# A change to a kernel

A Trainium2 kernel in raw Bass. Each change is traced through the code before it is run; then its result is given, and at the end why.

## The inputs

From the reference program:

~~~python
kernel_name = 'mk_decoder_preln_d4_seqx_r8_1fc3be'
~~~

The reference program's inputs, by name, type and shape:

~~~text
x: float32 [4, 256, 256]
ctx_1024: float32 [4, 256, 128]
fside_BxS2xS2_0: float32 [4, 256, 256]
fside_BxSx2_0: float32 [4, 256, 2]
L0_attn_norm_w: float32 [256]
L0_attn_in_proj_w: float32 [6448, 256]
L0_attn_conv_w: float32 [3072, 4]
L0_attn_conv_b: float32 [3072]
L0_attn_dt_bias: float32 [48]
L0_attn_A_log: float32 [48]
L0_attn_D_param: float32 [48]
L0_attn_inner_norm_w: float32 [3072]
L0_attn_out_proj_w: float32 [256, 3072]
L0_attn_conv_state: float32 [1, 3072, 3]
L0_attn_ssm_state: float32 [1, 48, 128, 64]
L0_xattn_Wq: float32 [128, 128]
L0_xattn_bq: float32 [128]
L0_xattn_Wk: float32 [128, 128]
L0_xattn_bk: float32 [128]
L0_ffn_gate_w: float32 [256, 64]
L0_ffn_gate_proj: float32 [64, 256, 96]
L0_ffn_up_proj: float32 [64, 256, 96]
L0_ffn_down_proj: float32 [64, 96, 256]
L1_attn_Wq: float32 [256, 256]
L1_attn_bq: float32 [256]
L1_attn_Wk: float32 [256, 256]
L1_attn_bk: float32 [256]
L1_attn_Wv: float32 [256, 256]
L1_attn_bv: float32 [256]
L1_attn_Wo: float32 [256, 256]
L1_attn_bo: float32 [256]
L1_xattn_in_proj_w: float32 [256, 128]
L1_xattn_conv_w: float32 [256, 4]
L1_xattn_conv_b: float32 [256]
L1_xattn_x_proj_w: float32 [40, 256]
L1_xattn_dt_proj_w: float32 [256, 8]
L1_xattn_dt_proj_b: float32 [256]
L1_xattn_A_log: float32 [256, 16]
L1_xattn_D: float32 [256]
L1_ffn_weight: float32 [256, 256]
L1_ffn_bias: float32 [256]
L2_attn_Wq: float32 [256, 256]
L2_attn_Wk: float32 [64, 256]
L2_attn_Wv: float32 [64, 256]
L2_attn_Wo: float32 [256, 256]
L2_ffn_w_r: float32 [256]
L2_ffn_b_r: float32 []
L2_ffn_w1: float32 [256, 1024]
L2_ffn_b1: float32 [1024]
L2_ffn_w2: float32 [1024, 256]
L2_ffn_b2: float32 [256]
L3_attn_W_in: float32 [8224, 256]
L3_attn_W_out: float32 [256, 2048]
L3_attn_gamma: float32 [2048]
L3_attn_beta: float32 [2048]
L3_attn_D: float32 [32, 64]
L3_xattn_Wq: float32 [256, 256]
L3_xattn_Wkv: float32 [128, 512]
L3_xattn_Wout: float32 [256, 256]
L3_xattn_bout: float32 [256]
L3_ffn_wg: float32 [256, 8]
L3_ffn_w1: float32 [8, 128, 256]
L3_ffn_w2: float32 [8, 256, 128]
~~~

## The kernel

This version passes the check below. Parts that the changes do not touch are left out, as marked.

~~~python
from contextlib import ExitStack
import numpy as np
import concourse.bass as bass
from concourse import mybir
F32 = mybir.dt.float32
BF16 = mybir.dt.bfloat16
ALU = mybir.AluOpType
ACT = mybir.ActivationFunctionType
AX = mybir.AxisListType.X
P = 128
B = 4
S = 256
D = 256
KT = D // P
ST = S // P
NT = B * ST
CTX = 128
LN_EPS = 1e-5
NEG = -1e30
EXP_LN = "natural_log_exp_and_others"
# ... lines 21 to 24 left out
SEM_EARLY, SEM_LATE = 250, 251
class Stage:
# ... lines 27 to 30 left out
    def sem(self, *names):
        new = [self.nc.alloc_semaphore(f"{self.name}_{n}", num=SEM_BASE + len(self.sems) + i)
               for i, n in enumerate(names)]
        self.sems += new
        return new if len(new) > 1 else new[0]
    def sbuf(self, name, shape, dtype=F32):
        return self.stack.enter_context(self.nc.sbuf_tensor(f"{self.name}_{name}", shape, dtype))
    def psum(self, name, shape, dtype=F32):
        return self.stack.enter_context(self.nc.psum_tensor(f"{self.name}_{name}", shape, dtype))
    def block(self):
        return self.nc.Block()
    def __exit__(self, *exc):
        if exc[0] is None:
            self.nc.all_engine_barrier(sems_to_clear=range(SEM_BASE, SEM_BASE + max(1, len(self.sems))))
            for s in self.sems:
                self.nc.release_semaphore(s)
            self.stack.close()
        return False
def in_order(engine, sem):
    count = [0]
    def link(instruction):
        count[0] += 1
        instruction.then_inc(sem, 1)
        engine.wait_ge(sem, count[0])
        return instruction
    return link
def newton_rsqrt(nc, link, y, v, t):
    link(nc.vector.tensor_tensor(t, y, y, ALU.mult))
    link(nc.vector.tensor_tensor(t, t, v, ALU.mult))
# ... lines 60 to 65 stand in the diff
        mv = st.sbuf("mv", [P, NT, 2])
        var = st.sbuf("var", [P, NT])
        logv = st.sbuf("logv", [P, NT])
        rstd = st.sbuf("rstd", [P, NT])
        tmp = st.sbuf("tmp", [P, NT])
        pt = st.psum("pt", [P, B, KT, S])
        v_chain, var_ready, a_chain, rstd_ready, xn_ready, transposed, copied, added = st.sem(
            "v_chain", "var_ready", "a_chain", "rstd_ready", "xn_ready", "transposed", "copied", "added")
        loaded, w_in = st.sem("loaded", "w_in")
        if rms:
            norm_w = st.sbuf("norm_w", [P, KT])
        with st.block() as block:
            @block.sync
            def _(sp):
                if rms:
                    sp.dma_start(norm_w[:, :], g["in"]["norm_w"]).then_inc(loaded, 16)
                for to, of in loads:
                    sp.dma_start(to, of).then_inc(w_in, 16)
                if loads:
                    sp.wait_ge(w_in, 16 * len(loads))
                if early:
                    sp.wait_ge(*early)
            @block.vector
            def _(dve):
                link = in_order(dve, v_chain)
                def factors(src, turn, eps, raw):
                    for t in range(NT):
                        nc.vector.bn_stats(stats[:, t, :], src[:, t, :])
                    link(nc.vector.memset(tmp[:, :], 0.0))
                    for t in range(NT - 1):
                        nc.vector.bn_aggr(mv[:, t, :], stats[:, t, :])
                    link(nc.vector.bn_aggr(mv[:, NT - 1, :], stats[:, NT - 1, :]))
                    if raw:
                        link(nc.vector.tensor_tensor(tmp[:, :], mv[:, :, 0], mv[:, :, 0], ALU.mult))
                        link(nc.vector.tensor_tensor(tmp[:, :], tmp[:, :], mv[:, :, 1], ALU.add))
                        nc.vector.tensor_scalar(var[:, :], tmp[:, :], eps, None, ALU.add).then_inc(var_ready, 1)
                    else:
                        nc.vector.tensor_scalar(var[:, :], mv[:, :, 1], eps, None, ALU.add).then_inc(var_ready, 1)
                    dve.wait_ge(rstd_ready, turn)
                    newton_rsqrt(nc, link, rstd[:, :], var[:, :], tmp[:, :])
                factors(res, 1, LN_EPS, False)
                for t in range(NT):
                    nc.vector.tensor_scalar(xn[:, t, :], res[:, t, :], mv[:, t, 0:1], rstd[:, t:t + 1],
                                            ALU.subtract, ALU.mult).then_inc(xn_ready, 1)
                if rms:
                    dve.wait_ge(xn_ready, NT)
                    factors(xn, 2, LN_EPS, True)
                    for t in range(NT):
                        dve.wait_ge(added, t + 1)
                        nc.vector.tensor_scalar(xn[:, t, :], xn[:, t, :], rstd[:, t:t + 1], None,
                                                ALU.mult).then_inc(xn_ready, 1)
                for b in range(B):
                    dve.wait_ge(transposed, b + 1)
                    if rms:
                        dve.wait_ge(loaded, 16)
                        for k in range(KT):
                            nc.vector.tensor_scalar(xT[:, k, b, :], pt[:, b, k, :], norm_w[:, k:k + 1], None,
                                                    ALU.mult)
                    elif b % 2 == 0:
                        nc.vector.tensor_copy(xT[:, :, b, :], pt[:, b, :, :])
            @block.scalar
            def _(act):
                nc.scalar.preload_act_table_set(EXP_LN)
                for turn in range(1, 2 + rms):
                    for to in ones_in[:1] if turn == 1 else ones_in[1:]:
                        n, groups = to.shape[0], to.shape[1]
                        nc.scalar.copy(to, g["ones"][0:n, None, :].broadcast_to([n, groups, S]))
                    act.wait_ge(var_ready, turn)
                    nc.scalar.activation(logv[:, :], var[:, :], ACT.Ln).then_inc(a_chain, 1)
                    act.wait_ge(a_chain, turn)
                    nc.scalar.activation(rstd[:, :], logv[:, :], ACT.Exp, scale=-0.5).then_inc(rstd_ready, 1)
                if not rms:
                    for b in range(1, B, 2):
                        act.wait_ge(transposed, b + 1)
                        nc.scalar.copy(xT[:, :, b, :], pt[:, b, :, :])
            @block.gpsimd
            def _(pool):
                if rms:
                    for t in range(NT):
                        pool.wait_ge(xn_ready, t + 1)
                        nc.gpsimd.tensor_tensor(res[:, t, :], res[:, t, :], xn[:, t, :], ALU.add).then_inc(added, 1)
            @block.tensor
# ... lines 148 to 153 stand in the diff
                                                       xn[:, ST * b + t, k * P:(k + 1) * P], g["ident"][:, :])
                    last.then_inc(transposed, 1)
L0_H, L0_HD, L0_N, L0_CONV = 48, 64, 128, 4
L0_I = L0_H * L0_HD
HQ = 16
L0_J = L0_I // P
L0_G = 4
L0_HQ = L0_H // L0_G
def mamba2(nc, g):
    I = g["in"]
    with Stage(nc, "l0w") as wst:
        w_in = wst.sbuf("w_in", [P, KT, 2 * L0_I + 2 * L0_N + L0_H])
        w_out = wst.sbuf("w_out", [P, L0_J, D])
        h0 = wst.sbuf("h0", [P, L0_I])
        chan = wst.sbuf("chan", [P, L0_J, 10])
        heads = wst.sbuf("heads", [L0_H, 2])
        pick = wst.sbuf("pick", [102, P], BF16)
        rowsL = wst.sbuf("rowsL", [102, 2, L0_HQ, S], BF16)
        rowsR = wst.sbuf("rowsR", [102, 2, L0_HQ, S], BF16)
        normalize(nc, g, [(heads[:, :], I["l0_heads"]), (w_in[:, :, :], I["l0_w_in"]), (chan[:, :, :], I["l0_chan"]),
                          (pick[:, :], I["l0_pick"])],
                  rms=True, ones_in=[rows[:, slot, :, :] for slot in range(2) for rows in (rowsL, rowsR)])
        mamba2_stream(nc, g, w_in, w_out, h0, chan, heads, pick, rowsL, rowsR)
def mamba2_stream(nc, g, w_in, w_out, h0, chan, heads, pick, rowsL, rowsR):
    res, xT, xn, ident, identb, maskT = g["res"], g["xT"], g["xn"], g["ident"], g["identb"], g["maskT"]
    I = g["in"]
    SC = S + P
    XC, BC, CC, DT = L0_I, 2 * L0_I, 2 * L0_I + L0_N, 2 * L0_I + 2 * L0_N
# ... lines 182 to 211 left out
    with Stage(nc, "l0") as st:
# ... lines 213 to 232 left out
        dt, bT, hc = xn[0:L0_H, 0:6, :], xn[:, 6, :], xn[:, 7, :]
        px = st.psum("px", [P, 512])
        pz = st.psum("pz", [P, 512])
        pt = st.psum("pt", [P, 512])
        pd = st.psum("pd", [P, 2, 512])
        ph = st.psum("ph", [P, 512])
        py = st.psum("py", [P, 512])
        po = st.psum("po", [P, 512])
        (h0_in, w_out_in, rows, pool_chain, neg_exp, neg_done) = st.sem(
            "h0_in", "w_out_in", "rows", "pool_chain", "neg_exp", "neg_done")
        (x_proj, ident_done, edge_done, tap_done, th_done, xf_done, pt_written, pt_read, pd_done, ph_done,
         dec_done, ec_done, gg_done, hc_done, xd_done, py_done, y_done, sq_done, sum_done, z_done, thz_done,
         sz_done, yg_done, out_done, sg_done) = st.sem(
# ... lines 246 to 248 left out
        (dt_act, dt_dve, split_done, ms_done, log_done, guess, v_chain, res_done) = st.sem(
            "dt_act", "dt_dve", "split_done", "ms_done", "log_done", "guess", "v_chain", "res_done")
        EDGE = 7
        with st.block() as block:
# ... lines 253 to 268 left out
            def _(pe):
# ... lines 270 to 272 left out
                def project(out, c0, w, b):
                    for k in range(KT):
                        last = nc.tensor.matmul(out, w_in[:, k, c0:c0 + w], xT[:, k, b, :],
                                                start=(k == 0), stop=(k == KT - 1))
                    return last
                for n in range(FIRST, END):
# ... lines 279 to 283 left out
                    if has(u):
# ... lines 285 to 287 left out
                        for t in range(ST):
                            last = nc.tensor.transpose(pt[:, t * P:(t + 1) * P], xf[:, u % RX, t * P:(t + 1) * P],
                                                       ident[:, :])
# ... lines 291 to 305 left out
                        two = slice(64 * (j % 2), 64 * (j % 2) + 35)
# ... lines 307 to 317 left out
                    if has(u):
# ... lines 319 to 322 left out
                        for e in range(2):
                            half = slice(e * L0_HD, (e + 1) * L0_HD)
                            nc.tensor.matmul(py[half, 0:S], xtok[:, u % 2, 0, half], gg[:, e, 0:S],
                                             start=True, stop=False)
                        for e in range(2):
                            half = slice(e * L0_HD, (e + 1) * L0_HD)
                            last = nc.tensor.matmul(py[half, P:S], xtok[:, u % 2, 1, half], gg[:, e, S:SC],
# ... lines 330 to 350 left out
                    if b is not None:
                        if 3 in ks:
                            project(pt[0:L0_H, S:2 * S], DT, L0_H, b).then_inc(pt_written, 1)
                        if 8 in ks:
                            project(pt[:, S:2 * S], BC, L0_N, b).then_inc(pt_written, 1)
                        if 10 in ks:
                            project(pt[:, S:2 * S], CC, L0_N, b).then_inc(pt_written, 1)
                        if 12 in ks:
                            nc.tensor.matmul(pt[:, S:2 * S], bT[:, 0:P], cT[:, b % 2, :],
                                             start=True, stop=True).then_inc(pt_written, 1)
                        if 14 in ks:
                            nc.tensor.matmul(pt[:, S:S + P], bT[:, P:S], cT[:, b % 2, P:S],
                                             start=True, stop=True).then_inc(pt_written, 1)
                    b, k = norm_step(n)
                    if b is not None and k == 4:
                        pe.wait_ge(sum_done, (b + 1) * (L0_J - 1))
                        for t in range(ST):
                            last = nc.tensor.matmul(pt[:, S + t:S + t + 1], ssum[:, b % 2, t * P:(t + 1) * P],
# ... lines 369 to 371 left out
            def _(act):
                nc.scalar.activation(neg_a[:, :], heads[:, 1:2], ACT.Exp).then_inc(neg_exp, 1)
                for n in range(FIRST, END):
# ... lines 375 to 380 left out
                    if has(n):
# ... lines 382 to 386 left out
                        nc.scalar.activation(acc[:, n % RA, :], px[:, 0:S], ACT.Identity,
                                             bias=chan[:, n % L0_J, 4:5], scale=chan[:, n % L0_J, 3:4]
                                             ).then_inc(ident_done, 1)
                    u = n - 1
                    if has(u):
# ... lines 392 to 394 left out
                        nc.scalar.activation(sg[:, u % 2, :], th[:, :], ACT.Identity, bias=1.0).then_inc(sg_done, 1)
                    u = n - 2
                    if has(u):
# ... lines 398 to 400 left out
                        nc.scalar.copy(xtok[:, u % 2, :, :], pt[:, 0:S].rearrange("p (t c) -> p t c", t=ST)
# ... lines 402 to 406 left out
                        nc.scalar.activation(dec[:, u % 2, :, :], pd[:, :, 0:SC], ACT.Exp).then_inc(dec_done, 1)
                        act.wait_ge(ph_done, u + 1)
                        nc.scalar.activation(ec[:, u % 2, :], ph[:, 0:S], ACT.Exp).then_inc(ec_done, 1)
# ... lines 410 to 425 left out
                    if has(u):
# ... lines 427 to 429 left out
                        nc.scalar.activation(thz[:, u % 2, :], pz[:, 0:S], ACT.Tanh, scale=0.5).then_inc(thz_done, 1)
# ... lines 431 to 434 left out
                    if b is not None:
                        if 3 in ks:
                            if b >= 1:
                                act.wait_ge(split_done, b)
                            nc.scalar.activation(dt[:, 0, :], pt[0:L0_H, S:2 * S], ACT.Identity,
                                                 bias=heads[:, 0:1]).then_inc(pt_read, 1)
# ... lines 441 to 443 left out
                        if 5 in ks:
                            act.wait_ge(dt_act, 3 * b + 1)
                            nc.scalar.activation(dt[:, 2, :], dt[:, 1, :], ACT.Exp, scale=-1.0).then_inc(dt_act, 1)
                        if 8 in ks:
                            nc.scalar.copy(bT[:, :], pt[:, S:2 * S]).then_inc(pt_read, 1)
                        if 10 in ks:
                            if b >= 2:
                                act.wait_ge(ph_done, (b - 1) * L0_J)
                            nc.scalar.copy(cT[:, b % 2, :], pt[:, S:2 * S]).then_inc(pt_read, 1)
                        if 12 in ks:
                            if b >= 2:
                                act.wait_ge(gg_done, (b - 1) * L0_J)
                            nc.scalar.copy(m3[:, b % 2, 0:S], pt[:, S:2 * S]).then_inc(pt_read, 1)
                        if 14 in ks:
                            nc.scalar.copy(m3[:, b % 2, S:SC], pt[:, S:S + P]).then_inc(pt_read, 1)
                    if bn is not None and kn == 4:
                        nc.scalar.copy(small[:, 0, :], pt[:, S:S + ST]).then_inc(pt_read, 1)
                    if (b is not None and 6 in ks) or (bn is not None and kn == 6):
                        nc.scalar.preload_act_table_set(EXP_LN)
                        if b is not None:
                            act.wait_ge(dt_act, 3 * b + 2)
                            nc.scalar.activation(dt[:, 3, :], dt[:, 2, :], ACT.Ln, bias=1.0).then_inc(dt_act, 1)
                        if bn is not None:
                            act.wait_ge(ms_done, bn + 1)
                            nc.scalar.activation(small[:, 2, :], small[:, 1, :], ACT.Ln).then_inc(log_done, 1)
                            act.wait_ge(log_done, bn + 1)
                            nc.scalar.activation(small[:, 3, :], small[:, 2, :], ACT.Exp,
                                                 scale=-0.5).then_inc(guess, 1)
# ... lines 472 to 508 left out
            def _(dve):
# ... lines 510 to 520 left out
                for n in range(FIRST, END):
                    b, k = norm_step(n)
                    if b is not None and k == 7:
                        dve.wait_ge(guess, b + 1)
                        newton_rsqrt(nc, link, small[:, 3, :], small[:, 1, :], small[:, 4, :])
                        dve.wait_ge(out_done, (b + 1) * L0_J)
                        for t in range(ST):
                            nc.vector.scalar_tensor_tensor(
                                out=res4(res)[:, b, t, :], in0=po[:, t * D:(t + 1) * D], scalar=small[:, 3, t:t + 1],
                                in1=res4(res)[:, b, t, :], op0=ALU.mult, op1=ALU.add).then_inc(res_done, 1)
# ... lines 531 to 621 left out
    for _ in range(n):
# ... lines 623 to 633 left out
    at = 32 * (h % groups)
# ... lines 635 to 644 left out
        last = nc.tensor.matmul(out.rearrange("p (n c) -> p n c", c=P)[:, 0:3:2, :], identb[:, :],
                                maskT[:, None, :].broadcast_to([P, 2, P]), start=False, stop=True)
    return last
def context_mix(nc, g):
    res, xT, I = g["res"], g["xT"], g["in"]
    with Stage(nc, "l0xw") as wst:
        w = wst.sbuf("w", [CTX, 2, CTX])
        bias = wst.sbuf("bias", [CTX, 2])
        normalize(nc, g, [(w[:, :, :], I["l0x_w"]), (bias[:, :], I["l0x_b"]), (g["ctxT"][:, :, :], I["ctxT"])])
        with Stage(nc, "l0x") as st:
# ... lines 655 to 662 left out
            proj, qk_done, energy, max_done, att_done, v_chain, scaled, transp, attT_done, mixed, added = st.sem(
                "proj", "qk_done", "energy", "max_done", "att_done", "v_chain", "scaled", "transp", "attT_done",
                "mixed", "added")
            with st.block() as block:
                @block.tensor
                def _(pe):
                    for b in range(B + 1):
# ... lines 670 to 683 left out
                        if b >= 1:
                            i = b - 1
                            pe.wait_ge(scaled, KT * (i + 1))
# ... lines 687 to 702 left out
                def _(act):
                    for b in range(B + 1):
                        if b < B:
# ... lines 706 to 708 left out
                            for n in range(2):
                                last = nc.scalar.activation(qk[:, b % 2, n, :], pp[:, b % 2, n, :], ACT.Identity,
                                                            bias=bias[:, n:n + 1])
                            last.then_inc(qk_done, 1)
                        if b >= 1:
# ... lines 714 to 716 left out
                            nc.scalar.copy(attT[:, (b - 1) % 2, :, :], pT[:, (b - 1) % 2, :, :]).then_inc(attT_done, 1)
                        if b < B:
# ... lines 719 to 721 left out
                            for n in range(KT):
                                nc.scalar.activation(att[:, b % 2, n, :], pE[:, b % 2, n, :], ACT.Exp,
                                                     bias=small[:, b % 2, 0, n:n + 1],
                                                     accum_out=small[:, b % 2, 1, n:n + 1]).then_inc(att_done, 1)
                @block.vector
                def _(dve):
                    link = in_order(dve, v_chain)
                    for b in range(B + 1):
                        if b < B:
# ... lines 731 to 733 left out
                            for n in range(KT):
                                dve.wait_ge(att_done, KT * b + n + 1)
                                link(nc.vector.reciprocal(small[:, b % 2, 2, n:n + 1], small[:, b % 2, 1, n:n + 1]))
                                nc.vector.tensor_scalar(att[:, b % 2, n, :], att[:, b % 2, n, :],
                                                        small[:, b % 2, 2, n:n + 1], None, ALU.mult).then_inc(scaled, 1)
# ... lines 739 to 744 left out
def mixture(nc, g):
    res, xT, I = g["res"], g["xT"], g["in"]
    TOK = B * S
    with Stage(nc, "moe") as wst:
# ... lines 749 to 752 left out
        with Stage(nc, "moer") as st:
# ... lines 754 to 759 left out
            loaded, logits, v_chain, shifted, exp_done = st.sem("loaded", "logits", "v_chain", "shifted", "exp_done")
            with st.block() as block:
                @block.sync
                def _(sp):
                    sp.dma_start(gate[:, :, :], I["moe_gate"]).then_inc(loaded, 16)
                @block.tensor
                def _(pe):
                    pe.wait_ge(loaded, 16)
                    for t in range(NT):
                        for k in range(KT):
                            last = nc.tensor.matmul(pl[:, t, :], xT[:, k, t // ST, (t % ST) * P:(t % ST + 1) * P],
                                                    gate[:, k, :], start=(k == 0), stop=(k == KT - 1))
                    last.then_inc(logits, 1)
                @block.scalar
                def _(act):
                    nc.scalar.copy(xb[:, :, :], xT[:, :, :, :].rearrange("p k b s -> p k (b s)"))
                    act.wait_ge(shifted, 1)
                    nc.scalar.activation(prob[:, :, :], rest[:, :, :], ACT.Exp).then_inc(exp_done, 1)
                @block.gpsimd
                def _(pool):
                    nc.gpsimd.memset(acc[:, :, :], 0.0)
                @block.vector
                def _(dve):
# ... lines 783 to 787 left out
                    nc.vector.tensor_tensor(rest[:, :, :], pl[:, :, :], across(small[:, 0, :, None]),
                                            ALU.subtract).then_inc(shifted, 1)
# ... lines 790 to 806 left out
        with nc.Fori(0, MOE_E // MOE_UNROLL) as turn, Stage(nc, "moee") as st:
            R, U = MOE_RING, MOE_UNROLL
# ... lines 809 to 829 left out
            loads = st.sem(*[f"loaded{r}" for r in range(R)])
            (cast, wt_ready, g_done, u_done, g_read, u_read, exp_done, one_plus, ln_done, inv_done, gated, h_done,
             o_done, o_act, o_dve, used) = st.sem(
                "cast", "wt_ready", "g_done", "u_done", "g_read", "u_read", "exp_done", "one_plus", "ln_done",
                "inv_done", "gated", "h_done", "o_done", "o_act", "o_dve", "used")
            with st.block() as block:
                @block.sync
                def _(sp):
                    for e in range(U):
                        if e >= R:
                            sp.wait_ge(cast, e - R + 1)
                        sp.dma_start(wf[:, e % R, :, :], I["moe_up"][turn * U + e]).then_inc(loads[e % R], 16)
                        sp.dma_start(df[:, e % R, :], I["moe_down"][turn * U + e]).then_inc(loads[e % R], 16)
                @block.gpsimd
                def _(pool):
                    def cast_weights(e):
                        pool.wait_ge(loads[e % R], 32 * (e // R + 1))
# ... lines 847 to 890 left out
                def _(act):
                    nc.scalar.preload_act_table_set(EXP_LN)
                    for e in range(U + LAG):
                        if e < U:
# ... lines 895 to 900 left out
                            nc.scalar.activation(ex[:, e % 4, :], gb[:, e % 4, :], ACT.Exp,
                                                 scale=-1.0).then_inc(exp_done, 1)
# ... lines 903 to 910 left out
                        if 1 <= e <= U:
# ... lines 912 to 915 left out
                            nc.scalar.activation(lx[:, i % 2, :], ex[:, i % 4, :], ACT.Ln).then_inc(ln_done, 1)
                            act.wait_ge(ln_done, i + 1)
                            nc.scalar.activation(ex[:, i % 4, :], lx[:, i % 2, :], ACT.Exp,
                                                 scale=-1.0).then_inc(inv_done, 1)
# ... lines 920 to 959 left out
                def _(dve):
                    nc.vector.tensor_copy(accb[:, :, :], acc[:, :, :]).then_inc(rounded, 1)
                    dve.wait_ge(rounded, 1)
                    nc.vector.tensor_tensor(res[:, :, :], res[:, :, :], accb[:, :, :], ALU.add)
# ... lines 964 to 977 left out
def project_heads(nc, g, name, items, v, stacks):
# ... lines 979 to 982 left out
    with Stage(nc, name) as st:
# ... lines 984 to 995 left out
        with st.block() as block:
# ... lines 997 to 1019 left out
            def _(act):
# ... lines 1021 to 1027 left out
                else:
                    for u, ((w, ws, bias, tables, src, out), half) in enumerate(units):
# ... lines 1030 to 1035 left out
                        nc.scalar.activation(qf[0:width, u % 2, :], pm[0:width, u % 2, :], ACT.Identity,
                                             bias=0.0 if bias is None else bias).then_inc(taken, 1)
# ... lines 1038 to 1043 left out
            def _(pool):
                nc.gpsimd.memset(vaug[:, :, :, hd:hd + 1], 1.0)
# ... lines 1046 to 1078 left out
            def _(sp):
                for u, ((w, ws, bias, tables, src, out), half) in enumerate(units):
                    width = w.shape[2]
                    sp.wait_ge(split_done, u + 1)
                    for e in range(2):
                        sp.dma_start(out[:, 2 * half + e, :, :].rearrange("n w t -> w n t"),
                                     parts[0:width, u % 2, :, e * S:(e + 1) * S]).then_inc(sent[u % 2], 16)
                sp.wait_ge(sent[0], 32 * ((len(units) + 1) // 2))
                sp.wait_ge(sent[1], 32 * (len(units) // 2))
# ... lines 1088 to 1090 left out
def attend(nc, g, name, H, HD, NKV, causal, scale, qparts, kparts, stacks, vaug, w_out, b_out):
    res, ident, identb = g["res"], g["ident"], g["identb"]
# ... lines 1093 to 1104 left out
    with Stage(nc, name) as st:
# ... lines 1106 to 1136 left out
        with st.block() as block:
# ... lines 1138 to 1157 left out
            def _(pool):
                nc.gpsimd.memset(vb[:, :, :, :, HD + 1:], 0.0)
                for u in range(B):
                    if u >= 2:
                        pool.wait_ge(used, (u - 1) * NQ)
                    nc.gpsimd.tensor_copy(vb[:, u % 2, :, :, 0:HD + 1], vaug[:, u * ST:(u + 1) * ST, :, :]
                                          ).then_inc(v_in, 1)
# ... lines 1165 to 1257 left out
            def _(act):
# ... lines 1259 to 1261 left out
                for i in STEPS:
                    at = i - LAG
                    if 0 <= at < N:
# ... lines 1265 to 1267 left out
                        if causal:
                            nc.scalar.activation(ex[:, at % XR, 0, :], pS[:, at % 2, 0, :], ACT.Exp, scale=scale)
                            nc.scalar.activation(ex[:, at % XR, 1, P:S], pS[:, at % 2, 1, P:S], ACT.Exp,
                                                 scale=scale).then_inc(exp_done, 1)
                        else:
                            nc.scalar.activation(ex[:, at % XR, :, :], pS[:, at % 2, :, :], ACT.Exp,
                                                 scale=scale).then_inc(exp_done, 1)
# ... lines 1275 to 1356 left out
def causal_attention(nc, g):
    I, xT = g["in"], g["xT"]
    H, HD = 16, 16
    src = xT[:, :, :, :].rearrange("p k b s -> p k (b s)")
    with Stage(nc, "l1") as st:
        w = st.sbuf("w", [P, KT, 4, D])
        bias = st.sbuf("bias", [P, 2, KT])
# ... lines 1364 to 1372 left out
def rotary_attention(nc, g):
    I, xT = g["in"], g["xT"]
    H, HD, NKV = 32, 8, 8
# ... lines 1376 to 1391 left out
def positional_cross(nc, g):
    I, xT = g["in"], g["xT"]
    H, HD = 32, 8
# ... lines 1395 to 1419 left out
def axial_tables(nc, g, rope):
    I = g["in"]
# ... lines 1422 to 1429 left out
            def _(sp):
                sp.dma_start(pos[:, :], I["l3x_pos"]).then_inc(loaded, 16)
                sp.dma_start(meta[:, :], I["l3x_meta"]).then_inc(loaded, 16)
# ... lines 1433 to 1454 left out
            def _(act):
                for n in range(2):
                    act.wait_ge(ready, n + 1)
                    nc.scalar.activation(rope[:, n, :], rope[:, n, :], ACT.Sin).then_inc(sine, 1)
# ... lines 1459 to 1461 left out
def mamba1(nc, g):
    res, xn, I = g["res"], g["xn"], g["in"]
    with Stage(nc, "m1w") as wst:
        w_in = wst.sbuf("w_in", [CTX, M1_E])
# ... lines 1466 to 1475 left out
                def _(act):
                    nc.scalar.activation(a[:, :, :], a[:, :, :], ACT.Exp).then_inc(exp_done, 1)
                @block.vector
                def _(dve):
                    dve.wait_ge(exp_done, 1)
                    nc.vector.tensor_scalar(a[:, :, :], a[:, :, :], -1.0, None, ALU.mult)
# ... lines 1482 to 1485 left out
        with Stage(nc, "m1a") as st:
# ... lines 1487 to 1495 left out
            with st.block() as block:
# ... lines 1497 to 1518 left out
                def _(pool):
                    nc.gpsimd.memset(raw[:, :, :, 0:M1_C - 1], 0.0).then_inc(zeroed, 1)
                @block.scalar
                def _(act):
# ... lines 1523 to 1535 left out
                    for n in range(M1_ET):
# ... lines 1537 to 1542 left out
                        nc.scalar.activation(soft[:, 2, n, :], soft[:, 1, n, :], ACT.Exp,
                                             scale=-1.0).then_inc(a_chain, 1)
                        act.wait_ge(a_chain, 3 * n + 3)
                        nc.scalar.activation(soft[:, 3, n, :], soft[:, 2, n, :], ACT.Ln,
                                             bias=1.0).then_inc(soft_done, 1)
# ... lines 1548 to 1577 left out
                def _(sp):
                    sp.wait_ge(xd_done, 1)
                    sp.dma_start(g["bc_rows"][:, :], xd[M1_R:, :]).then_inc(sent, 16)
                    sp.wait_ge(sent, 16)
        with Stage(nc, "m1b") as st:
            CH, NCH, R = M1_CH, M1_N // M1_CH, 3
# ... lines 1584 to 1591 left out
            pt = st.psum("pt", [P, 2, ST, D])
# ... lines 1593 to 1599 left out
                def _(sp):
                    for b in range(B):
                        if b >= 2:
                            sp.wait_ge(hc_done, (b - 1) * U)
                        sp.dma_start(bc[:, b % 2, :, :], g["bc_rows"][None, :, b * S:(b + 1) * S]
                                     .broadcast_to([P, 2 * M1_N, S])).then_inc(bc_in[b], 16)
                @block.scalar
                def _(act):
                    act.wait_ge(zeroed, 1)
                    for i, (b, n, c) in enumerate(units):
                        if i >= R:
                            act.wait_ge(scanned, i - R + 1)
                        for q in range(CH):
                            last = nc.scalar.activation(dA[:, i % R, q, 1:S], delta[:, n, b * S + 1:(b + 1) * S],
                                                        ACT.Exp, scale=a[:, n, c * CH + q:c * CH + q + 1])
                        last.then_inc(decays, 1)
                @block.gpsimd
                def _(pool):
                    nc.gpsimd.memset(dA[:, :, :, 0:1], 0.0).then_inc(zeroed, 1)
                    for i, (b, n, c) in enumerate(units):
                        if n == 0 and c == 0:
                            pool.wait_ge(bc_in[b], 16)
                        if i >= R:
                            pool.wait_ge(scanned, i - R + 1)
                        nc.gpsimd.tensor_tensor(dBu[:, i % R, :, :],
                                                du[:, n, None, b * S:(b + 1) * S].broadcast_to([P, CH, S]),
                                                bc[:, b % 2, c * CH:(c + 1) * CH, :], ALU.mult).then_inc(inputs, 1)
# ... lines 1627 to 1675 left out
                            last = nc.tensor.matmul(py[:, b % 2, n, :], g["ident"][:, :], hc[:, i % R, q, :],
                                                    start=(c == 0 and q == 0), stop=(c == NCH - 1 and q == CH - 1))
# ... lines 1678 to 1681 left out
def ternary(nc, g):
    res, xT, I = g["res"], g["xT"], g["in"]
    with Stage(nc, "l1fw") as wst:
        w = wst.sbuf("w", [P, KT, D])
        bias = wst.sbuf("bias", [P, D])
        normalize(nc, g, [(w[:, :, :], I["l1f_w"]), (bias[:, :], I["l1f_b"])])
        with Stage(nc, "l1f") as st:
# ... lines 1689 to 1692 left out
            pt = st.psum("pt", [P, KT, 512])
# ... lines 1694 to 1716 left out
                def _(pool):
                    for t in range(NT):
                        nc.gpsimd.tensor_tensor(res[:, t, :], res[:, t, :], bias[:, :], ALU.add).then_inc(added, 1)
# ... lines 1720 to 1738 left out
def half_tokens(nc, g, behind=(), behind_in=None):
    res, xT, I = g["res"], g["xT"], g["in"]
# ... lines 1741 to 1747 left out
        before = wst.sbuf("before", [P, ST, S])
# ... lines 1749 to 1768 left out
                def _(sp):
                    sp.wait_ge(score_row, 1)
                    sp.dma_start(g["score_row"].rearrange("a (t p) -> (a t) p", p=P), by_tile[:, :]).then_inc(sent, 16)
                    sp.wait_ge(sent, 16)
                    sp.dma_start(row[:, :], g["score_row"].broadcast_to([P, TOK])).then_inc(row_in, 16)
# ... lines 1774 to 1784 left out
                            nc.tensor.transpose(po[0:NT, 0, 0:P], score[:, :], g["ident"][:, :]).then_inc(turned, 1)
# ... lines 1786 to 1802 left out
                def _(act):
                    for to, of in behind:
                        act.dma_start(to, of).then_inc(behind_in, 16)
                    for u in range(2 * MOD_FT):
                        f, half = u // 2, u % 2
                        act.wait_ge(up, u + 1)
                        nc.scalar.activation(hT[:, f, half * HALF:(half + 1) * HALF], ph[:, u % 4, :],
                                             ACT.Gelu_apprx_tanh, bias=b1[:, f:f + 1]).then_inc(h_done, 1)
# ... lines 1811 to 1840 left out
    res, xT, I = g["res"], g["xT"], g["in"]
# ... lines 1842 to 1845 left out
        earlier = wst.sbuf("earlier", [P, TOP_E, TOP_E])
# ... lines 1847 to 1893 left out
                def _(act):
                    act.wait_ge(shifted, 1)
                    nc.scalar.activation(gs[:, :, :], gs[:, :, :], ACT.Exp).then_inc(exp_done, 1)
                    for e in range(TOP_E):
                        for half in range(2):
                            act.wait_ge(up, 2 * e + half + 1)
                            if e >= 2:
                                act.wait_ge(down, 4 * (e - 1))
                            nc.scalar.activation(hT[:, e % 2, half * HALF:(half + 1) * HALF], ph[:, half, :],
                                                 ACT.Relu).then_inc(h_done, 1)
# ... lines 1904 to 1942 left out
PAIR = 2
def quant_linear(nc, g, name, G, xT, wT, kt, out, table_next, add_to=None):
# ... lines 1945 to 1956 left out
        pt = st.psum("pt", [P, G4 * max(kt * P, 128)])
# ... lines 1958 to 1966 left out
            def _(act):
                act.wait_ge(ratio, 1)
                nc.scalar.activation(sm[:, 1, :], sm[:, 0, :], ACT.Ln).then_inc(a_chain, 1)
                act.wait_ge(a_chain, 1)
                nc.scalar.activation(sm[:, 2, :], sm[:, 1, :], ACT.Exp, scale=0.5).then_inc(guess, 1)
                nc.scalar.preload_act_table_set(table_next)
                act.wait_ge(wrow_ps, 1)
                nc.scalar.copy(wrow[:, :, :], pw[:, :, :]).then_inc(wrow_done, 1)
                act.wait_ge(q_turned, 1)
                nc.scalar.copy(qT[:, :, :, :, :].rearrange("p e k n c -> p (e k n c)"), pq[:, :]).then_inc(qT_done, 1)
# ... lines 1977 to 2038 left out
                        last = nc.tensor.matmul(pw[:, e, n * P:(n + 1) * P], wbc[:, e, n, :], g["ident"][:, :],
                                                start=True, stop=True)
# ... lines 2041 to 2058 left out
    res, xT, I = g["res"], g["xT"], g["in"]
# ... lines 2060 to 2075 left out
                    def _(act):
                        nc.scalar.activation(sig[:, :, :], h[:, :, 0:EXP_I], ACT.Sigmoid).then_inc(sig_done, 1)
                        nc.scalar.preload_act_table_set(EXP_LN)
                    @block.vector
                    def _(dve):
                        link = in_order(dve, v_chain)
                        dve.wait_ge(sig_done, 1)
                        link(nc.vector.tensor_tensor(sig[:, :, :], sig[:, :, :], h[:, :, 0:EXP_I], ALU.mult))
                        nc.vector.tensor_tensor(sig[:, :, :], sig[:, :, :], h[:, :, EXP_I:2 * EXP_I],
                                                ALU.mult).then_inc(a_done, 1)
                        dve.wait_ge(turned, 1)
                        nc.vector.tensor_copy(aT[:, :, 0, :].rearrange("p (n e) s -> p n e s", e=PAIR)[:, turn],
                                              pt[:, :, :])
                    @block.tensor
                    def _(pe):
                        pe.wait_ge(a_done, 1)
                        for e in range(PAIR):
                            for t in range(ST):
                                last = nc.tensor.transpose(pt[:, e, t * P:(t + 1) * P], sig[:, e * ST + t, :],
                                                           g["ident"][:, :])
                        last.then_inc(turned, 1)
# ... lines 2097 to 2103 left out
def mamba3(nc, g, before=None):
    I = g["in"]
    with Stage(nc, "l3w") as wst:
        w_in = wst.sbuf("w_in", [P, KT, 4 * L3_I + L3_H])
# ... lines 2108 to 2133 left out
    ident, identb, maskT = g["ident"], g["identb"], g["maskT"]
    w_in, chan, rowsL, rowsR = m["w_in"], m["chan"], m["rowsL"], m["rowsR"]
# ... lines 2136 to 2151 left out
        py = st.psum("py", [P, 512])
# ... lines 2153 to 2232 left out
            def _(pool):
                for j in range(L3_J):
                    pool.wait_ge(ys_done, j + 1)
                    nc.gpsimd.tensor_tensor(yz[:, j, :], ys[:, j % 2, :], sz[:, j % 2, :],
                                            ALU.mult).then_inc(yz_done, 1)
# ... lines 2238 to 2274 left out
    res, xT = g["res"], g["xT"]
    w_in, w_out, gw, rowsL, rowsR = m["w_in"], m["w_out"], m["gw"], m["rowsL"], m["rowsR"]
# ... lines 2277 to 2297 left out
            def _(pool):
                if start is not None:
                    nc.gpsimd.tensor_copy(xin[:, :, :], xT[:, :, start, :]).then_inc(x_in, 1)
# ... lines 2301 to 2390 left out
            def _(sp):
                if start is not None:
                    sp.wait_ge(split_done, 1)
                    for q in range(L3_G):
                        for n in range(3):
                            at = 32 * q + n
                            of = slice(q, L3_H, L3_G)
                            sp.dma_start(rowsR[at:at + 1, :, :], cs[of, n, :]).then_inc(rows, 16)
                            sp.dma_start(rowsL[at + 3:at + 4, :, :], cs[of, 3 + n, :]).then_inc(rows, 16)
                    sp.wait_ge(rows, 16 * 6 * L3_G)
# ... lines 2401 to 2411 left out
        at = np.arange(heads * hd).reshape(heads // n, n, hd)
# ... lines 2413 to 2496 left out
            def _(sp):
                sp.dma_start(g["ctxT"][:, :, :], g["in"]["ctxT"]).then_inc(loaded, 16)
                sp.wait_ge(loaded, 16)
def build(nc, I, out, stages=range(12)):
    ctx = ExitStack()
    g = {"in": I}
    def sbuf(name, shape, dtype=F32):
        return ctx.enter_context(nc.sbuf_tensor(name, shape, dtype))
# ... lines 2505 to 2520 left out
                def _(dve):
                    nc.vector.memset(g["ones"][:, :], 1.0)
                @block.sync
                def _(sp):
                    sp.dma_start(res[:, :, :], I["x"].rearrange("b (t p) d -> p (b t) d", p=P)).then_inc(loaded, 16)
                    sp.dma_start(g["ident"][:, :], I["ident"]).then_inc(loaded, 16)
                    sp.dma_start(g["identb"][:, :], I["identb"]).then_inc(loaded, 16)
                    sp.dma_start(g["maskT"][:, :], I["maskT"]).then_inc(loaded, 16)
                    sp.dma_start(g["mask"][:, :], I["mask"]).then_inc(loaded, 16)
                    sp.wait_ge(loaded, 16 * 5)
# ... lines 2531 to 2544 left out
                def _(sp):
                    sp.dma_start(out.rearrange("b (t p) d -> p (b t) d", p=P), res[:, :, :]).then_inc(stored, 16)
                    sp.wait_ge(stored, 16)
def kernel(**inputs):
# ... lines 2549 to 2552 left out
    I = {name: nc.dram_tensor(f"in_{name}", a.shape, mybir.dt.from_np(a.dtype), kind="ExternalInput").ap()
# ... lines 2554 to 2558 left out
~~~

## The check

Each version is built for the chip and then run in the instruction-level simulator with its race detector on. The run must end, and the outputs must be finite and agree with the reference within bounds. A version can fail by a data race, a semaphore race, a deadlock, NaN or inf, wrong values, a read of memory that it has not written, or a refusal by the build. The simulator fills memory that was never written with NaN and refuses most reads of bytes that still belong to an earlier tile. The race detector takes semaphore waits and drains, with what follows from them, as order. Queue order serves between TensorE's matmuls and transposes, except in the row-tile case below; on another engine it does not order a compute instruction's write after an earlier compute instruction's read, whatever the distance. It also counts as data races, when nothing orders them, two engines on one PSUM bank and 32-partition quadrant, reads included; two matmuls from different row tiles of one tiling mode into one bank and quadrant; and two Pool instructions in which different Q7 cores both read or both write the same 16 partitions, the cores being counted from each operand's start partition. A wait on an engine's compute instruction covers its earlier compute instructions. Most reads of SBUF or PSUM bytes last written under another tensor's name are refused, padding included.

## Change 1, to the kernel above

~~~diff
--- before.py
+++ after.py
@@ -60,6 +60,8 @@
     link(nc.vector.tensor_scalar(t, t, -0.5, 1.5, ALU.mult, ALU.add))
     link(nc.vector.tensor_tensor(y, y, t, ALU.mult))
 def normalize(nc, g, loads=(), rms=False, early=None, ones_in=()):
+    if not rms:
+        return normalize_by_halves(nc, g, loads, early)
     res, xn, xT = g["res"], g["xn"], g["xT"]
     with Stage(nc, f"ln{g['stage']}") as st:
         stats = st.sbuf("stats", [P, NT, 6])
@@ -148,6 +150,128 @@
             def _(pe):
                 for b in range(B):
                     pe.wait_ge(xn_ready, NT * rms + ST * (b + 1))
+                    for k in range(KT):
+                        for t in range(ST):
+                            last = nc.tensor.transpose(pt[:, b, k, t * P:(t + 1) * P],
+                                                       xn[:, ST * b + t, k * P:(k + 1) * P], g["ident"][:, :])
+                    last.then_inc(transposed, 1)
+def normalize_by_halves(nc, g, loads, early):
+    res, xn, xT = g["res"], g["xn"], g["xT"]
+    H = NT // 2
+    with Stage(nc, f"ln{g['stage']}") as st:
+        stats = st.sbuf("stats", [P, NT, 6])
+        mv = st.sbuf("mv", [P, NT, 2])
+        y = st.sbuf("y", [P, 2, NT])
+        w = st.sbuf("w", [P, 2, NT])
+        shift = st.sbuf("shift", [P, NT])
+        var = st.sbuf("var", [P, NT])
+        logv = st.sbuf("logv", [P, NT])
+        pt = st.psum("pt", [P, B, KT, 512])
+        stats_done, moments, root, half_root, refine, rstd, shifted, xn_v, xn_a, transposed, w_in, var_ready, log_done = st.sem(
+            "stats_done", "moments", "root", "half_root", "refine", "rstd", "shifted", "xn_v", "xn_a", "transposed",
+            "w_in", "var_ready", "log_done")
+        with st.block() as block:
+            @block.sync
+            def _(sp):
+                for to, of in loads:
+                    sp.dma_start(to, of).then_inc(w_in, 16)
+                if loads:
+                    sp.wait_ge(w_in, 16 * len(loads))
+                if early:
+                    sp.wait_ge(*early)
+            @block.vector
+            def _(dve):
+                def stat(t):
+                    nc.vector.bn_stats(stats[:, t, :], res[:, t, :]).then_inc(stats_done, 1)
+                def aggregate(t):
+                    dve.wait_ge(stats_done, t + 1)
+                    nc.vector.bn_aggr(mv[:, t, :], stats[:, t, :]).then_inc(moments, 1)
+                def half(h):
+                    return slice(h * H, (h + 1) * H)
+                def guess(h):
+                    dve.wait_ge(moments, (h + 1) * H)
+                    nc.vector.tensor_scalar(var[:, half(h)], mv[:, half(h), 1], LN_EPS, None,
+                                            ALU.add).then_inc(var_ready, 1)
+                def newton_a(h):
+                    dve.wait_ge(root, h + 1)
+                    nc.vector.scalar_tensor_tensor(out=w[:, 0, half(h)], in0=var[:, half(h)], scalar=1.0,
+                                                   in1=y[:, 0, half(h)], op0=ALU.mult, op1=ALU.mult
+                                                   ).then_inc(half_root, 1)
+                def newton_b(h):
+                    dve.wait_ge(half_root, h + 1)
+                    nc.vector.scalar_tensor_tensor(out=w[:, 1, half(h)], in0=w[:, 0, half(h)], scalar=-0.5,
+                                                   in1=y[:, 0, half(h)], op0=ALU.mult, op1=ALU.mult
+                                                   ).then_inc(refine, 1)
+                def newton_c(h):
+                    dve.wait_ge(refine, h + 1)
+                    nc.vector.scalar_tensor_tensor(out=y[:, 1, half(h)], in0=w[:, 1, half(h)], scalar=1.5,
+                                                   in1=y[:, 0, half(h)], op0=ALU.add, op1=ALU.mult
+                                                   ).then_inc(rstd, 1)
+                def shifts(h):
+                    dve.wait_ge(rstd, h + 1)
+                    nc.vector.scalar_tensor_tensor(out=shift[:, half(h)], in0=mv[:, half(h), 0], scalar=-1.0,
+                                                   in1=y[:, 1, half(h)], op0=ALU.mult, op1=ALU.mult
+                                                   ).then_inc(shifted, 1)
+                def scaled(t):
+                    nc.vector.tensor_scalar(xn[:, t, :], res[:, t, :], mv[:, t, 0:1], y[:, 1, t:t + 1],
+                                            ALU.subtract, ALU.mult).then_inc(xn_v, 1)
+                for t in range(H):
+                    stat(t)
+                stat(4)
+                for t in range(H):
+                    aggregate(t)
+                stat(5)
+                guess(0)
+                stat(6)
+                stat(7)
+                newton_a(0)
+                aggregate(4)
+                aggregate(5)
+                newton_b(0)
+                aggregate(6)
+                aggregate(7)
+                newton_c(0)
+                guess(1)
+                shifts(0)
+                scaled(0)
+                scaled(1)
+                newton_a(1)
+                newton_b(1)
+                newton_c(1)
+                shifts(1)
+                scaled(4)
+                scaled(5)
+                for b in range(0, B, 2):
+                    dve.wait_ge(transposed, b + 1)
+                    nc.vector.tensor_copy(xT[:, :, b, :], pt[:, b, :, 0:S])
+                dve.wait_ge(transposed, B)
+                nc.vector.tensor_copy(xT[:, 0, B - 1, :], pt[:, B - 1, 0, 0:S])
+            @block.scalar
+            def _(act):
+                nc.scalar.preload_act_table_set(EXP_LN)
+                for h in range(2):
+                    at = slice(h * H, (h + 1) * H)
+                    act.wait_ge(var_ready, h + 1)
+                    nc.scalar.activation(logv[:, at], var[:, at], ACT.Ln).then_inc(log_done, 1)
+                    act.wait_ge(log_done, h + 1)
+                    nc.scalar.activation(y[:, 0, at], logv[:, at], ACT.Exp, scale=-0.5).then_inc(root, 1)
+                for h in range(2):
+                    act.wait_ge(rstd, h + 1)
+                    act.wait_ge(shifted, h + 1)
+                    for t in (h * H + 2, h * H + 3):
+                        nc.scalar.activation(xn[:, t, :], res[:, t, :], ACT.Identity, bias=shift[:, t:t + 1],
+                                             scale=y[:, 1, t:t + 1]).then_inc(xn_a, 1)
+                act.wait_ge(transposed, 2)
+                nc.scalar.copy(xT[:, :, 1, :], pt[:, 1, :, 0:S])
+                act.wait_ge(transposed, B)
+                nc.scalar.copy(xT[:, 1, B - 1, :], pt[:, B - 1, 1, 0:S])
+            @block.tensor
+            def _(pe):
+                for b in range(B):
+                    if b % 2 == 0:
+                        pe.wait_ge(xn_v, b + 2)
+                    else:
+                        pe.wait_ge(xn_a, b + 1)
                     for k in range(KT):
                         for t in range(ST):
                             last = nc.tensor.transpose(pt[:, b, k, t * P:(t + 1) * P],
~~~

### Trace

1. The diff has two hunks. The first makes `normalize` return `normalize_by_halves(nc, g, loads, early)` when `rms` is false, so `ones_in` is not forwarded. The second closes the old tensor block and adds the new function: tiles `stats`, `mv`, `y`, `w`, `shift`, `var`, `logv`, a PSUM tile `pt [P, B, KT, 512]`, thirteen semaphores, a new DVE order in halves of four tiles, half of the scaling on ACT, and PE waits on `xn_v` and `xn_a`.

2. Hunk one: who loses ones? The only printed caller with `ones_in` is `mamba2`, which passes `rms=True` and stays on the old path. The old loop with `rms` false took only `ones_in[:1]`, so a non-rms caller could have had one such tile filled. The call in `mamba3` (lines 2108 to 2133) is left out; its `rowsL` and `rowsR` need their other rows from somewhere, but who fills them is not shown. The printed callers `context_mix` and `ternary` pass loads alone.

3. PSUM: 4*2*512*4 bytes = 16384 bytes per partition, the whole of PSUM, against 8 KiB before. Does a caller hold PSUM at that moment? `context_mix` and `ternary` open only SBUF tiles before the call, and each opens its inner Stage after it; `Stage.__exit__` closes the stack. The left-out callers cannot be seen. The tile itself fits exactly. SBUF goes from `var, logv, rstd, tmp` at 32 bytes each to 64+64+32+32+32 = 224 bytes, about 96 bytes of growth, so no sum is needed. Semaphores are thirteen against ten or so, fewer than stage `l0` allocates from the same base.

4. Statistics on DVE. Order: stat 0,1,2,3,4; aggregate 0..3; stat 5; guess(0); stat 6,7. `stats_done` counts in tile order, since stat is called 0..7. `aggregate(0)` waits 1, `aggregate(3)` waits 4, `aggregate(4)` waits 5, `aggregate(7)` waits 8; stat 7 was issued earlier, so the last wait can be met. Each read of `stats[:, t, :]` has its writer covered. `guess(0)` waits `moments` 4, which is aggregates 0..3; `guess(1)` waits 8, after aggregates 4..7 have been issued. `var` is therefore built from finished moments in both halves.

5. The Newton chain, half 0. ACT waits `var_ready` 1, does Ln into `logv[:, 0:4]`, waits `log_done` 1, and does Exp into `y[:, 0, 0:4]` with `root` 1. DVE `newton_a(0)` waits `root` 1 and reads `var` and `y0`. Is `var`, DVE's own earlier write, ordered? The Trainium skill's VectorE page says a same-engine read-after-write is not made safe by the automatic DRAIN after each op, and the race detector takes semaphore waits and drains as order, so a wait or an explicit drain is needed. `root` 1 follows from ACT having waited on `var_ready` 1, so the order holds transitively. `newton_b` waits `half_root`, `newton_c` waits `refine`, `shifts` waits `rstd`; all use h+1, and each has one increment per half from one engine.

6. Arithmetic: w0 = v*1*y; w1 = (w0*-0.5)*y = -0.5*v*y*y; y1 = (w1+1.5)*y. That equals the old `newton_rsqrt` result. `shift` = -mean*y1, and ACT gives res*y1 + shift = (res-mean)*y1, the same as DVE's subtract then multiply. Rounding differs only at fp32 level.

7. Could write-after-read bite? Halves use columns 0:4 and 4:8 of `var`, `logv`, `y`, `w` and `shift`, and the two planes of `y` and `w` are distinct. No byte is written twice inside the function, so neither DVE nor ACT overwrites anything read earlier. `xn` and `xT` were last used in a former stage, which ended at `all_engine_barrier`.

8. Scaling. `scaled(0)` and `scaled(1)` come after `shifts(0)`, whose wait on `rstd` 1 covers `y[:, 1, 0:4]`; `mv` is covered by `guess`. `scaled(4)` and `scaled(5)` come after `shifts(1)` with `rstd` 2. ACT at h=0 waits `rstd` 1 and `shifted` 1, then writes tiles 2 and 3; at h=1 it waits 2 and 2, then tiles 6 and 7. All eight tiles are written once: DVE 0,1,4,5; ACT 2,3,6,7.

9. Deadlock? ACT handles both halves' Ln and Exp before its first `xn` tile, so it needs `var_ready` 2 first. DVE issues `guess(1)` after `newton_c(0)`, which needs only `root` 1. `newton_a(1)` needs `root` 2, which ACT supplies from `var_ready` 2. DVE waits on `transposed` only after `scaled(5)`. The cycle is open.

10. PE waits. b=0: `xn_v` 2 is tiles 0,1. b=1: `xn_a` 2 is tiles 2,3. b=2: `xn_v` 4 is tiles 4,5. b=3: `xn_a` 4 is tiles 6,7. The transposes read `xn[:, ST*b+t]`, the same pairs. Each final value is reached exactly. `g["ident"]` was loaded in `build`.

11. Bank conflicts. Batch b and k occupy bank 2b+k. DVE reads banks 0,1 after `transposed` 1 while PE may write 2..7. ACT reads 2,3 after 2; DVE reads 4,5 after 3. Both engines then read batch 3: DVE `pt[:, 3, 0, 0:S]` is bank 6, ACT `pt[:, 3, 1, 0:S]` is bank 7. The PSUM page counts two readers on one bank and quadrant as a collision, but these banks differ; the 512 padding is what separates them. With the old 256 spacing they would have met. Only columns 0:S are read, and both transposes (t*P for t=0,1) fill them.

12. Output cover: `xT` batches 0 and 2 by DVE, 1 by ACT, 3 split into k=0 by DVE and k=1 by ACT. Every part is written once, over disjoint ranges.

13. Operand rules. `scalar_tensor_tensor` inputs all start at partition 0, so no quadrant mismatch arises. ACT's Identity with pointer bias and scale is the form `mamba2_stream` uses. DVE reads of PSUM have one tensor input. The ScalarE page says cheap functions such as copy and identity sit in every set, so `EXP_LN` remains usable. The loads on SP still wait for their full total before the block ends, and `early` is forwarded.

14. Weighing: no fault is established in the printed lines. The riskiest new access is the shared batch 3 readout, closed by `pt = st.psum("pt", [P, B, KT, 512])` with DVE on `[B - 1, 0]` and ACT on `[B - 1, 1]`. What remains is the unseen callers: a non-rms `ones_in`, or PSUM held across the call. The forecast is a pass.

Verdict before the run: it passes the check (chance of passing: 87 in 100).

### Result

The version passed the check. It also gave the right result on a Trainium2 chip.

## Why change 1 passed

A near version failed with a data race:

~~~text
PsumBankConflict: PSUM bank conflict (core 0): Activation READ(ln1_pt) and the earlier DVE READ(ln1_pt) both use PSUM bank 3, partitions 0-31, and nothing orders them: the earlier instruction is DVE instruction #1041 and engine Activation is only synchronized with DVE instructions through #1038.
Prior Instruction I-9169 : DVE TensorCopy wait:S[ln1_transposed]>=4 out=[dt.float32@xT_set+768:[[2048, 128], [1, 256]]] in=[dt.float32@ln1_pt_set+1536:[[2048, 128], [1, 256]]] 
Current Instruction I-9192 : ACT TensorCopy wait:S[ln1_transposed]>=4 out=[dt.float32@xT_set+1792:[[2048, 128], [1, 256]]] in=[dt.float32@ln1_pt_set+1792:[[2048, 128], [1, 256]]] 
~~~

From that version to this one:

~~~diff
--- before.py
+++ after.py
@@ -167,5 +167,5 @@
         var = st.sbuf("var", [P, NT])
         logv = st.sbuf("logv", [P, NT])
-        pt = st.psum("pt", [P, B, KT, S])
+        pt = st.psum("pt", [P, B, KT, 512])
         stats_done, moments, root, half_root, refine, rstd, shifted, xn_v, xn_a, transposed, w_in, var_ready, log_done = st.sem(
             "stats_done", "moments", "root", "half_root", "refine", "rstd", "shifted", "xn_v", "xn_a", "transposed",
@@ -244,7 +244,7 @@
                 for b in range(0, B, 2):
                     dve.wait_ge(transposed, b + 1)
-                    nc.vector.tensor_copy(xT[:, :, b, :], pt[:, b, :, :])
+                    nc.vector.tensor_copy(xT[:, :, b, :], pt[:, b, :, 0:S])
                 dve.wait_ge(transposed, B)
-                nc.vector.tensor_copy(xT[:, 0, B - 1, :], pt[:, B - 1, 0, :])
+                nc.vector.tensor_copy(xT[:, 0, B - 1, :], pt[:, B - 1, 0, 0:S])
             @block.scalar
             def _(act):
@@ -263,7 +263,7 @@
                                              scale=y[:, 1, t:t + 1]).then_inc(xn_a, 1)
                 act.wait_ge(transposed, 2)
-                nc.scalar.copy(xT[:, :, 1, :], pt[:, 1, :, :])
+                nc.scalar.copy(xT[:, :, 1, :], pt[:, 1, :, 0:S])
                 act.wait_ge(transposed, B)
-                nc.scalar.copy(xT[:, 1, B - 1, :], pt[:, B - 1, 1, :])
+                nc.scalar.copy(xT[:, 1, B - 1, :], pt[:, B - 1, 1, 0:S])
             @block.tensor
             def _(pe):
~~~

The likeliest break is the split of batch `B - 1`: after `dve.wait_ge(transposed, B)` and `act.wait_ge(transposed, B)`, DVE copies k=0 and ACT copies k=1, with no order between them. What separates them is `pt = st.psum("pt", [P, B, KT, 512])`: 512 fp32 are 2048 bytes, one bank per (b, k), so the two reads use banks 6 and 7. The eight banks exactly fill the 16 KiB of a partition.

In the near version, `[P, B, KT, S]` with S = 256 gave each batch one bank. The message names the pair: DVE #1041 (I-9169) reads from element 1536, ACT I-9192 from element 1792. Both lie in bank 3, elements 1536 to 2047, and ACT is synchronized with DVE only through #1038. Both instructions wait on the same `transposed` value, which orders each after PE, not after the other.

The deciding rule stands in the check and in the Trainium skill's PSUM page: two engines on one bank and quadrant collide when nothing orders them, reads included, even at disjoint columns.

The original kernel kept the 256 spacing safely because a whole batch, hence a whole bank, went to one engine: with `rms` false, DVE took even `b` and ACT odd `b`. The `0:S` slices keep the copies off the unwritten half of each bank.

The trace in hindsight. The forecast was right. Step 11 decided it: it put the batch 3 reads in banks 6 and 7, and its remark on the old spacing, "they would have met", is what the near version's run reports, in bank 3. Steps 2, 3 and 14 left callers open because their lines are left out; the pass settles, for the simulated run, that no lost `ones_in` or PSUM held across the call broke this version. The right result on the chip agrees with the pass.

To carry over. When a change splits one PSUM tile's readout between DVE and ACT, compute the bank of each slice from the tile's padded shape: disjoint columns do not help, and a shared semaphore wait does not order the two readers.
